# A change to a kernel

A Trainium2 kernel in raw Bass for eight cores. Each change is traced through the code before it is run; then its result is given, and at the end why.

## The inputs

From the reference program:

~~~python
kernel_name = 'mk_recurrent_d1_jaxref_1024_2a0748'
def setup_inputs(seed: int = 0):
    np.random.seed(seed)
    _w = jnp.asarray
    def _L0_attn_setup():
        import math
        import jax, jax.numpy as jnp
        import numpy as np
        NUM_HEADS = 8
        ATTN_STD = np.array([1.0, 2.0, 4.0, 8.0, 1.0, 2.0, 4.0, 8.0], dtype=np.float32)
        ATTN_OFFSET = np.array([-1.0, -2.0, -4.0, -8.0, -1.0, -2.0, -4.0, -8.0], dtype=np.float32)
        def _gaussian_attn_weights(qlen, dtype):
            stds = jnp.asarray(ATTN_STD, dtype=dtype)[:, None, None]
            offs = jnp.asarray(ATTN_OFFSET, dtype=dtype)[:, None, None]
            q = jnp.arange(qlen, dtype=dtype)[None, :, None]
            k = jnp.arange(qlen, dtype=dtype)[None, None, :]
            dist = k - q - offs
            inv_norm = 1.0 / (stds * math.sqrt(2.0 * math.pi))
            return inv_norm * jnp.exp(-0.5 * (dist / stds) ** 2)
        key = jax.random.key(seed)
        k1, k2, k3 = jax.random.split(key, 3)
        B, L, D = (2, 2048, 1024)
        values = jax.random.normal(k1, (B, L, D), dtype=jnp.float32)
        input_weights = 0.02 * jax.random.normal(k2, (D, D), dtype=jnp.float32)
        output_weight = 0.02 * jax.random.normal(k3, (D, D), dtype=jnp.float32)
        return {'values': values, 'input_weights': input_weights, 'output_weight': output_weight}
    _L0_attn_in = _L0_attn_setup()
    def _L0_ffn_setup():
        import jax, jax.numpy as jnp
        import numpy as np
        NUM_EXPERTS = 8
        HIDDEN = 1024
        FFN = 4096
        BATCH = 2
        SEQ = 2048
        key = jax.random.key(seed)
        k_x, k_g, k_u, k_d = jax.random.split(key, 4)
        scale_in = 1.0 / np.sqrt(HIDDEN)
        scale_mid = 1.0 / np.sqrt(FFN)
        return {'hidden_states': jax.random.normal(k_x, (BATCH, SEQ, HIDDEN), dtype=jnp.float32), 'Wg': jax.random.normal(k_g, (NUM_EXPERTS, HIDDEN, FFN), dtype=jnp.float32) * scale_in, 'Wu': jax.random.normal(k_u, (NUM_EXPERTS, HIDDEN, FFN), dtype=jnp.float32) * scale_in, 'Wd': jax.random.normal(k_d, (NUM_EXPERTS, FFN, HIDDEN), dtype=jnp.float32) * scale_mid}
    _L0_ffn_in = _L0_ffn_setup()
    _d = {
        "L0_attn_values": _L0_attn_in["values"],
        "L0_attn_input_weights": _L0_attn_in["input_weights"],
        "L0_attn_output_weight": _L0_attn_in["output_weight"],
        "L0_ffn_Wg": _L0_ffn_in["Wg"],
        "L0_ffn_Wu": _L0_ffn_in["Wu"],
        "L0_ffn_Wd": _L0_ffn_in["Wd"],
    }
    _x0 = _d["L0_attn_values"]
    _d["L0_attn_values"] = jax.random.normal(jax.random.fold_in(jax.random.key(seed), 1), (2, 8192, 1024), dtype=_x0.dtype)
    del _x0
    return _d
~~~

## The kernel

This version passes the check below.

~~~python
import numpy as np
from contextlib import ExitStack
import concourse.bass as bass
import concourse.mybir as mybir
from concourse.bass_utils import run_bass_kernel_spmd
F32 = mybir.dt.float32
F16 = mybir.dt.float16
BF16 = mybir.dt.bfloat16
I32 = mybir.dt.int32
AF = mybir.ActivationFunctionType
ALU = mybir.AluOpType
D = 1024
JC = 8
F = 4096
E = 8
R = 2048
HALO = 128
NT = (R + 2 * HALO) // 128
NM = R // 128
QB = 4
NH = 8
NS = 4
LO = [14, 28, 54, 108]
HI = [144, 160, 190, 252]
PW = [LO[s] + HI[s] for s in range(NS)]
PO = [sum(PW[:s]) for s in range(NS)]
A11, A12, A22, S1, S2, S3, S4 = range(7)
B11, B21, B22, T3, T1, T2, T4 = range(7)
PRODUCTS = [("a", A11, B11, True), ("c", S3, T3, True), ("a", S2, T2, False), ("b", A12, B21, True),
            ("a", S1, T1, False), ("c", A22, T4, False), ("a", S4, B22, False)]
C_BLOCKS = ((0, 0), (1, 1), (1, 0))
GPC = 4
NP = 2
NG = E * F // 256
NQ = NG // GPC
LAST = NP * NG + 2 * NP * NQ - 1
NGU = 4
NHS = GPC + 1
UNITS = []
for _c in range(NP * NQ):
    UNITS.append(("U", _c // NQ, _c % NQ, 0))
    if _c:
        UNITS += [("D", (_c - 1) // NQ, (_c - 1) % NQ, _j) for _j in range(2)]
    UNITS += [("U", _c // NQ, _c % NQ, _g) for _g in range(1, GPC)]
UNITS += [("D", NP - 1, NQ - 1, _j) for _j in range(2)]
AT = {_u: _k for _k, _u in enumerate(UNITS)}
N_U, N_AF, N_PL = [0], [0], [0]
for _u in UNITS:
    N_U.append(N_U[-1] + (_u[0] == "U"))
    N_AF.append(N_AF[-1] + (1 if _u[0] == "U" else 2))
    N_PL.append(N_PL[-1] + (3 if _u[0] == "U" else 6))
FINALS = []
_k = AT["D", 0, NQ - 1, 1]
for _f, (_after, _who, _send) in enumerate([(_k, "V", _k + 1), (_k, "V", _k + 1), (_k + 1, "V", _k + 2),
                                            (_k + 1, "G", _k + 1), (_k + 2, "G", _k + 2), (_k + 3, "G", _k + 3),
                                            (_k + 4, "G", _k + 4), (_k + 4, "V", _k + 4)]):
    FINALS.append((0, 2 * (_f // 4) + _f % 2 + 4 * (_f % 4 // 2), AT["D", 0, NQ - 1, _f // 4], _after, _who, _send))
_k = AT["D", NP - 1, NQ - 1, 1]
for _f, _who in enumerate(["VG", "VG", "VG", "VG", "VG", "VP", "VP", "VP"]):
    FINALS.append((1, 2 * (_f // 4) + _f % 2 + 4 * (_f % 4 // 2), AT["D", 1, NQ - 1, _f // 4], _k, _who, None))
F1 = 8
N_FV = [2 * sum("V" in t[4] for t in FINALS[:_f + 1]) for _f in range(16)]
N_FG = [2 * sum("G" in t[4] for t in FINALS[:_f + 1]) for _f in range(16)]
FB = [0, 1, 0, 1, 0, 1, 2, 3, 4, 5, 0, 1, 2, 3, 4, 5]
V_ORDER = [("T", 0), ("T", 1), ("V", 0, 0, 0), ("T", 2), ("V", 1, 0, 0), ("V", 2, 0, 0)]
V_ORDER += [("V", _i, 0, 1) for _i in range(3)] + [("V", _i, 1, 0) for _i in range(3)]
V_ORDER += [("T", 3), ("V", 3, 0, None)] + [("V", _i, 1, 1) for _i in range(3)]
V_ORDER += [("T", 4), ("V", 3, 1, None), ("T", 5)]
for _i in range(4, NT):
    V_ORDER.append(("V", _i, 0, None))
    if _i + 2 < NT:
        V_ORDER.append(("T", _i + 2))
    V_ORDER.append(("V", _i, 1, None))
V_BANK, V_FREE = {}, {}
_last = [_t[1:3] for _t in V_ORDER if _t[0] == "V" and _t[3] != 0]
for _t in V_ORDER:
    if _t[0] == "V" and _t[1:3] not in V_BANK:
        _n = len(V_BANK)
        V_FREE[_t[1:3]] = _last.index(list(V_BANK)[_n - 6]) + 1 if _n >= 6 else 0
        V_BANK[_t[1:3]] = _n % 6
class Mem:
    pass
def group(unit):
    return unit[1] * NG + unit[2] * GPC + unit[3]
def chunk(unit):
    return unit[1] * NQ + unit[2]
def finals_after(k, who):
    return [f for f, t in enumerate(FINALS) if t[3] == k and who in t[4]]
def att_cols(qb, h, kt):
    s = h % NS
    k0 = 128 * kt - 512 * qb
    a, b = max(0, k0 - LO[s]), min(512, k0 + HI[s])
    return a, b, PO[s] + a - (k0 - LO[s])
def pool_program(nc, m):
    g = nc.gpsimd
    g.dma_start(m.wiT[:, 0, :, :], m.wi_h[0]).then_inc(m.s_wi[0], 16)
    g.memset(m.ident[:, :], 0.0).then_inc(m.s_const, 1)
    g.wait_ge(m.s_const, 1)
    g.affine_select(out=m.ident[:, :], in_=m.ident[:, :], compare_op=ALU.not_equal, fill=1.0, base=0,
                    pattern=[[-1, 128]], channel_multiplier=1).then_inc(m.s_const, 1)
    g.memset(m.eps_c[:, :], 1e-5).then_inc(m.s_const, 1)
    g.iota(m.io_i[:, :], pattern=[[-1, PW[3]]], base=LO[3], channel_multiplier=1).then_inc(m.s_io, 1)
    g.wait_ge(m.s_io, 1)
    g.tensor_copy(m.io_f[:, :], m.io_i[:, :]).then_inc(m.s_io, 1)
    for iq in range(1, 4):
        g.wait_ge(m.s_x[iq - 1], 16)
        g.dma_start(m.wiT[:, iq, :, :], m.wi_h[iq]).then_inc(m.s_wi[iq], 16)
    g.wait_ge(m.s_xn, NT - 1)
    g.dma_start(m.woT[:, :, :], m.wo_h[:, :, :]).then_inc(m.s_wo, 16)
    def load_gu(n):
        g.dma_start(m.gu_raw(n), m.wgu_h[n % NG]).then_inc(m.s_gu[n % NGU], 16)
    def load_wd(n):
        for r in (T3, B11, B22, B21):
            g.dma_start(m.wd(r), m.wd_h[n % NQ, r]).then_inc(m.s_wd[r], 16)
    g.wait_ge(m.s_xn, NT)
    g.wait_ge(m.s_tp, NT)
    load_gu(0)
    load_gu(1)
    g.wait_ge(m.s_v, 2 * NT)
    load_wd(0)
    g.wait_ge(m.s_s, NM)
    load_gu(2)
    load_gu(3)
    def final_product(f):
        t = FINALS[f][1]
        g.wait_ge(m.s_fl[m.place(f)], m.landed(f))
        for dh in range(2):
            cols = slice(512 * dh, 512 * (dh + 1))
            y = m.g_sb[:, t, cols]
            g.wait_ge(m.s_fs, 2 * f + dh + 1)
            g.tensor_tensor(y, y, m.sf(f)[:, cols], op=ALU.mult).then_inc(m.s_fg, 1)
    def send(f):
        ps, t, _, _, who, _ = FINALS[f]
        r0 = 1024 * ps + 128 * t
        if f == 0:
            g.wait_ge(m.s_pre, 16 * 8)
        if who == "G":
            g.wait_ge(m.s_fg, N_FG[f])
        else:
            g.wait_ge(m.s_fv, N_FV[f])
        g.dma_start(m.out_h[r0:r0 + 128, :], m.g_sb[:, t, :], accum_op=ALU.add).then_inc(m.s_out[f % 4], 16)
    def final_sum(f):
        t = FINALS[f][1]
        g.wait_ge(m.s_fl[m.place(f)], m.landed(f))
        for dh in range(2):
            cols = slice(512 * dh, 512 * (dh + 1))
            y = m.g_sb[:, t, cols]
            g.wait_ge(m.s_fv, N_FV[f] - 1 + dh)
            g.tensor_tensor(y, y, m.xf(f)[:, cols], op=ALU.add).then_inc(m.s_fg, 1)
    for k, unit in enumerate(UNITS):
        if unit[0] == "U":
            n = group(unit)
            if n == 2:
                for b in range(4):
                    g.wait_ge(m.s_sst[b], 16 * (NM // 4))
            for i, (blk, tg, tu) in enumerate(((A11, 0, 1), (A22, 2, 3), (S3, 4, 5))):
                g.wait_ge(m.s_sl, 4 * N_U[k] + i + 1)
                g.wait_ge(m.s_c, 6 * k + 2 * i + 2)
                g.tensor_tensor(m.H(blk, n), m.tmp[:, tg, :], m.tmp[:, tu, :], op=ALU.mult).then_inc(m.s_pl, 1)
            if n + NGU < NP * NG:
                g.wait_ge(m.s_pr, 14 * (k + 1))
                load_gu(n + NGU)
        else:
            first = unit[2] == 0
            if first and unit[1]:
                for b in range(4):
                    g.wait_ge(m.s_out[b], 16 * (unit[3] + 1))
            for i, (th, dh) in enumerate(C_BLOCKS):
                for x in range(2):
                    y = m.g_sb[:, 4 * th + 2 * unit[3] + x, 512 * dh:512 * (dh + 1)]
                    if k == LAST:
                        g.wait_ge(m.s_sn, 6 * k + 2 * i + x + 1)
                    else:
                        g.wait_ge(m.s_c, 6 * k + 2 * i + x + 1)
                    if first:
                        g.tensor_copy(y, m.tmp[:, 2 * i + x, :]).then_inc(m.s_pl, 1)
                    else:
                        g.tensor_tensor(y, y, m.tmp[:, 2 * i + x, :], op=ALU.add).then_inc(m.s_pl, 1)
            if unit[3] == 1 and chunk(unit) + 1 < NP * NQ:
                g.wait_ge(m.s_pr, 14 * (k + 1))
                load_wd(chunk(unit) + 1)
        for f, t in enumerate(FINALS):
            if t[3] == k and t[4] == "G":
                final_product(f)
            elif t[3] == k and t[4] == "VG":
                final_sum(f)
            if t[5] == k:
                send(f)
def sync_program(nc, m):
    s = nc.sync
    for i in range(NT):
        if i >= 4:
            s.wait_ge(m.s_xn, i - 3)
        s.dma_start(m.x_t[:, i % 4, :], m.x_h[128 * i:128 * (i + 1), :]).then_inc(m.s_x[i % 4], 16)
    for t in range(NM):
        s.wait_ge(m.s_se, t + 1)
        s.dma_start(m.s_h[128 * t:128 * (t + 1), :], m.s_st(t)).then_inc(m.s_sst[t % 4], 16)
    for b in range(4):
        s.wait_ge(m.s_sst[b], 16 * (NM // 4))
    for t in range(8):
        s.wait_ge(m.s_pr, 14 * (20 + 4 * t))
        s.dma_start(m.out_h[128 * t:128 * (t + 1), :],
                    m.x_h[HALO + 128 * t:HALO + 128 * (t + 1), :]).then_inc(m.s_pre, 16)
    s.wait_ge(m.s_pr, 14 * (AT["U", 0, NQ - 1, GPC - 1] + 1))
    for f in range(16):
        r0 = 1024 * FINALS[f][0] + 128 * FINALS[f][1]
        if 4 <= f < F1:
            s.wait_ge(m.s_out[f - 4], 16)
        elif f == F1:
            for b in range(4):
                s.wait_ge(m.s_out[b], 32)
        elif f >= F1 + 2:
            s.wait_ge(m.s_pr, 14 * (AT["U", NP - 1, NQ - 1, min(f - F1 - 2, GPC - 1)] + 1))
        s.dma_start(m.sf(f), m.s_h[r0:r0 + 128, :]).then_inc(m.s_fl[m.place(f)], 16)
        if f >= F1:
            s.dma_start(m.xf(f), m.x_h[HALO + r0:HALO + r0 + 128, :]).then_inc(m.s_fl[m.place(f)], 16)
    def store(f, halves):
        ps, t, _, _, who, _ = FINALS[f]
        r0 = 1024 * ps + 128 * t
        for i in range(halves):
            cols = slice(D // halves * i, D // halves * (i + 1))
            if "G" in who:
                s.wait_ge(m.s_fg, N_FG[f] - (halves - 1 - i))
            else:
                s.wait_ge(m.s_fv, N_FV[f] - (halves - 1 - i))
            s.dma_start(m.out_h[r0:r0 + 128, cols], m.g_sb[:, t, cols]).then_inc(m.s_out[4], 16)
    for f, halves in ((8, 1), (9, 1), (10, 1), (11, 1), (13, 1), (12, 2), (14, 2), (15, 2)):
        store(f, halves)
    for b in range(4):
        s.wait_ge(m.s_out[b], 32)
    s.wait_ge(m.s_out[4], 16 * 11)
def act_program(nc, m):
    a = nc.scalar
    def table(s):
        std = float(2 ** s)
        inv_norm = 1.0 / (std * np.sqrt(2.0 * np.pi))
        o = LO[3] - LO[s]
        if s == 0:
            a.wait_ge(m.s_io, 2)
        else:
            a.wait_ge(m.s_pt, 3 * s)
        a.activation(m.ptmp[:, 0:PW[s]], m.io_f[:, o:o + PW[s]], AF.Square,
                     bias=1.0, scale=1.0 / std).then_inc(m.s_pt, 1)
        a.wait_ge(m.s_pt, 3 * s + 1)
        a.activation(m.ptmp[:, 0:PW[s]], m.ptmp[:, 0:PW[s]], AF.Exp, scale=-0.5).then_inc(m.s_pt, 1)
        a.wait_ge(m.s_pt, 3 * s + 2)
        a.mul(m.ptab[:, PO[s]:PO[s] + PW[s]], m.ptmp[:, 0:PW[s]], inv_norm).then_inc(m.s_pt, 1)
    def sqrt(i):
        a.wait_ge(m.s_ag, i + 1)
        a.activation(m.st(i)[:, 2:3], m.st(i)[:, 1:2], AF.Sqrt,
                     bias=m.eps_c[:, 0:1], scale=1.0).then_inc(m.s_sq, 1)
    a.wait_ge(m.s_const, 3)
    a.activation(m.ptmp[:, 0:1], m.eps_c[:, 0:1], AF.Sqrt)
    n_sq, v = 0, 0
    for item in V_ORDER:
        if item[0] == "T":
            i = item[1]
            while n_sq < min(NT, i + 2):
                sqrt(n_sq)
                n_sq += 1
            a.wait_ge(m.s_tp, i + 1)
            a.activation(m.xT_tile(i), m.bank_16(6 + i % 2).rearrange("p (a f) -> p a f", a=JC),
                         AF.Copy).then_inc(m.s_xT, 1)
            if i == NT - 1:
                table(0)
                table(1)
        elif item[3] != 0:
            _, i, ih, _ = item
            a.wait_ge(m.s_v, v + 1)
            a.activation(m.vtok(i)[:, 512 * ih:512 * (ih + 1)], m.bank(V_BANK[i, ih]), AF.Copy).then_inc(m.s_vt, 1)
            v += 1
            if (i, ih) == (NT - 2, 1):
                table(2)
    table(3)
    for b in range(0, NH * QB, 2):
        h, qb = b % NH, b // NH
        a.wait_ge(m.s_at, b + 1)
        a.activation(m.attT[:, h, 512 * qb:512 * (qb + 1)], m.bank(b % 4), AF.Copy).then_inc(m.s_ae[0], 1)
    for t in range(NM):
        a.wait_ge(m.s_s, t + 1)
        if t >= 4:
            a.wait_ge(m.s_sst[t % 4], 16 * (t // 4))
        a.activation(m.s_st(t), m.bank(4 + 2 * (t % 2), 1024), AF.Copy).then_inc(m.s_se, 1)
    def final_silu(f, dh):
        t, k = FINALS[f][1], FINALS[f][2]
        x, i = t % 2, [[0, None], [2, 1]][t // 4][dh]
        if i is None:
            a.wait_ge(m.s_af, N_AF[k] + x + 1)
        elif k == LAST:
            a.wait_ge(m.s_c, 6 * k + 2 * i + x + 1)
        else:
            a.wait_ge(m.s_pl, N_PL[k] + 2 * i + x + 1)
        y = m.g_sb[:, t, 512 * dh:512 * (dh + 1)]
        if f < F1:
            a.activation(y, y, AF.Silu).then_inc(m.s_fs, 1)
            return
        q = 2 * (f - F1) + dh
        users = [r for r in range(q) if FB[r] == FB[q]]
        if users:
            a.wait_ge(m.s_fv, N_FV[F1 - 1] + users[-1] + 1)
        elif FB[q] >= 2:
            a.wait_ge(m.s_c, 6 * LAST + (2 if FB[q] < 4 else 6))
        a.activation(m.fb(q), y, AF.Silu).then_inc(m.s_fs, 1)
    for k, unit in enumerate(UNITS):
        if k == LAST:
            a.wait_ge(m.s_af, N_AF[k])
            final_silu(F1, 0)
            final_silu(F1, 1)
        for i, bank in enumerate((m.a, m.c, m.a)):
            for x in range(2):
                if k:
                    step = i + 1 if UNITS[k - 1][0] == "U" else 2 * i + x + 1
                    a.wait_ge(m.s_pl, N_PL[k - 1] + step)
                    if 2 * i + x == 2 and UNITS[k - 1][0] == "U":
                        a.wait_ge(m.s_af, N_AF[k])
                a.wait_ge(m.s_pr, 14 * k + 2 * i + x + 1)
                a.activation(m.tmp[:, 2 * i + x, :], bank(k, x), AF.Copy).then_inc(m.s_sn, 1)
            if k == LAST and i < 2:
                final_silu(F1 + 1, i)
        if unit[0] == "U":
            for i in range(3):
                a.wait_ge(m.s_c, 6 * k + 2 * i + 1)
                a.activation(m.tmp[:, 2 * i, :], m.tmp[:, 2 * i, :], AF.Silu).then_inc(m.s_sl, 1)
            a.wait_ge(m.s_pr, 14 * k + 13)
            a.wait_ge(m.s_pl, N_PL[k] + 2)
            a.activation(m.tmp[:, 2, :], m.a(k, 0), AF.Silu).then_inc(m.s_sl, 1)
        for f, t in enumerate(FINALS):
            if t[3] == k and f not in (F1, F1 + 1):
                final_silu(f, 0)
                final_silu(f, 1)
def dve_program(nc, m):
    v = nc.vector
    def stats(i):
        v.wait_ge(m.s_x[i % 4], 16 * (i // 4 + 1))
        v.bn_stats(m.st(i)[:, 4:10], m.x_t[:, i % 4, 0:512]).then_inc(m.s_bn, 1)
        v.bn_stats(m.st(i)[:, 10:16], m.x_t[:, i % 4, 512:1024]).then_inc(m.s_bn, 1)
        v.wait_ge(m.s_bn, 2 * i + 2)
        v.bn_aggr(m.st(i)[:, 0:2], m.st(i)[:, 4:16]).then_inc(m.s_ag, 1)
    for i in range(NT):
        if i < 7:
            stats(i)
        if 6 <= i < NT - 1:
            stats(i + 1)
        v.wait_ge(m.s_sq, i + 1)
        v.reciprocal(m.st(i)[:, 3:4], m.st(i)[:, 2:3]).then_inc(m.s_rc, 1)
        v.wait_ge(m.s_rc, i + 1)
        if i >= 2:
            v.wait_ge(m.s_tp, i - 1)
        v.tensor_scalar(m.xn_b[:, i % 2, :], m.x_t[:, i % 4, :], m.st(i)[:, 0:1], m.st(i)[:, 3:4],
                        op0=ALU.subtract, op1=ALU.mult).then_inc(m.s_xn, 1)
    for b in range(1, NH * QB, 2):
        h, qb = b % NH, b // NH
        v.wait_ge(m.s_at, b + 1)
        v.tensor_copy(m.attT[:, h, 512 * qb:512 * (qb + 1)], m.bank(b % 4)).then_inc(m.s_ae[1], 1)
    def x_sum(r, ps):
        a21 = m.xT[:, ps, 0:4, 512:1024]
        if r == S1:
            v.tensor_tensor(m.X(S1, ps), a21, m.X(A22, ps), op=ALU.add).then_inc(m.s_xs, 1)
        elif r == S3:
            v.wait_ge(m.s_xs, 4 * ps + 1)
            v.tensor_tensor(m.X(S3, ps), m.X(A11, ps), a21, op=ALU.subtract).then_inc(m.s_xs, 1)
        elif r == S2:
            v.wait_ge(m.s_xs, 4 * ps + 1)
            v.tensor_tensor(m.X(S2, ps), m.X(S1, ps), m.X(A11, ps), op=ALU.subtract).then_inc(m.s_xs, 1)
        else:
            v.wait_ge(m.s_xs, 4 * ps + 3)
            v.tensor_tensor(m.X(S4, ps), m.X(A12, ps), m.X(S2, ps), op=ALU.subtract).then_inc(m.s_xs, 1)
    def gu_sums(n):
        w = lambda r: m.gu_sb[:, n % NGU, 1024 * r:1024 * (r + 1)]
        v.wait_ge(m.s_gu[n % NGU], 16 * (n // NGU + 1))
        v.tensor_tensor(w(T1), w(T3), w(B11), op=ALU.subtract).then_inc(m.s_cg, 1)
        v.wait_ge(m.s_cg, 4 * n + 1)
        v.tensor_tensor(w(T3), w(B22), w(T3), op=ALU.subtract).then_inc(m.s_cg, 1)
        v.tensor_tensor(w(T2), w(B22), w(T1), op=ALU.subtract).then_inc(m.s_cg, 1)
        v.wait_ge(m.s_cg, 4 * n + 3)
        v.tensor_tensor(w(T4), w(B21), w(T2), op=ALU.subtract).then_inc(m.s_cg, 1)
    def wd_sums(n, half):
        if half == 0:
            for r in (T3, B11, B22, B21):
                v.wait_ge(m.s_wd[r], 16 * (n + 1))
            v.tensor_tensor(m.wd(T1), m.wd(T3), m.wd(B11), op=ALU.subtract).then_inc(m.s_cw, 1)
            v.wait_ge(m.s_cw, 4 * n + 1)
            v.tensor_tensor(m.wd(T3), m.wd(B22), m.wd(T3), op=ALU.subtract).then_inc(m.s_cw, 1)
        else:
            v.tensor_tensor(m.wd(T2), m.wd(B22), m.wd(T1), op=ALU.subtract).then_inc(m.s_cw, 1)
            v.wait_ge(m.s_cw, 4 * n + 3)
            v.tensor_tensor(m.wd(T4), m.wd(B21), m.wd(T2), op=ALU.subtract).then_inc(m.s_cw, 1)
    v.wait_ge(m.s_at, NH * QB)
    for r in (S1, S3, S2, S4):
        x_sum(r, 0)
    gu_sums(0)
    gu_sums(1)
    def final_sums(f):
        t, who = FINALS[f][1], FINALS[f][4]
        v.wait_ge(m.s_fl[m.place(f)], m.landed(f))
        col = [slice(0, 512), slice(512, 1024)]
        y = [m.g_sb[:, t, c] for c in col]
        g = y if f < F1 else [m.fb(2 * (f - F1) + dh) for dh in range(2)]
        for dh in range(2):
            v.wait_ge(m.s_fs, 2 * f + dh + 1)
            if who == "VP":
                v.tensor_tensor(g[dh], g[dh], m.sf(f)[:, col[dh]], op=ALU.mult).then_inc(m.s_fx, 1)
            else:
                v.tensor_tensor(y[dh], g[dh], m.sf(f)[:, col[dh]], op=ALU.mult).then_inc(m.s_fv, 1)
        if who == "VP":
            n = 2 * sum(u[4] == "VP" for u in FINALS[:f])
            for dh in range(2):
                v.wait_ge(m.s_fx, n + dh + 1)
                v.tensor_tensor(y[dh], g[dh], m.xf(f)[:, col[dh]], op=ALU.add).then_inc(m.s_fv, 1)
    for k, unit in enumerate(UNITS):
        if k == LAST:
            final_sums(F1)
            final_sums(F1 + 1)
        if unit == ("U", NP - 1, NQ - 1, GPC - 1):
            wd_sums(chunk(unit), 1)
        turn = unit == ("U", 0, NQ - 1, GPC - 1)
        for i, bank in enumerate((m.b, m.a, m.c)):
            for x in range(2):
                if k < LAST:
                    t = m.tmp[:, 2 * i + x, :]
                    v.wait_ge(m.s_sn, 6 * k + 2 * i + x + 1)
                else:
                    th, dh = C_BLOCKS[i]
                    t = m.g_sb[:, 4 * th + 2 * unit[3] + x, 512 * dh:512 * (dh + 1)]
                    v.wait_ge(m.s_pl, N_PL[k] + 2 * i + x + 1)
                v.wait_ge(m.s_pr, 14 * k + 7 + 2 * i + x)
                v.tensor_tensor(t, t, bank(k, x), op=ALU.add).then_inc(m.s_c, 1)
            if turn:
                v.wait_ge(m.s_pr, 14 * k + 10)
                x_sum((S1, S3, S2)[i], 1)
        if turn:
            v.wait_ge(m.s_pr, 14 * (k + 1))
            x_sum(S4, 1)
        if unit[0] == "U":
            n = group(unit)
            if n == 2:
                for b in range(4):
                    v.wait_ge(m.s_sst[b], 16 * (NM // 4))
            nu = N_U[k]
            v.wait_ge(m.s_sl, 4 * nu + 4)
            v.wait_ge(m.s_pr, 14 * k + 14)
            v.tensor_tensor(m.H(A12, n), m.tmp[:, 2, :], m.a(k, 1), op=ALU.mult).then_inc(m.s_af, 1)
            v.wait_ge(m.s_pl, N_PL[k] + 3)
            v.tensor_tensor(m.H(S1, n), m.H(S3, n), m.H(A22, n), op=ALU.add).then_inc(m.s_hc, 1)
            v.wait_ge(m.s_hc, 4 * nu + 1)
            v.tensor_tensor(m.H(S3, n), m.H(A11, n), m.H(S3, n), op=ALU.subtract).then_inc(m.s_hc, 1)
            v.tensor_tensor(m.H(S2, n), m.H(S1, n), m.H(A11, n), op=ALU.subtract).then_inc(m.s_hc, 1)
            v.wait_ge(m.s_hc, 4 * nu + 3)
            v.wait_ge(m.s_af, N_AF[k + 1])
            v.tensor_tensor(m.H(S4, n), m.H(A12, n), m.H(S2, n), op=ALU.subtract).then_inc(m.s_hc, 1)
            if n + 2 < NP * NG:
                gu_sums(n + 2)
            if unit[3] == 2 or unit[3] == 3 and chunk(unit) + 1 < NP * NQ:
                wd_sums(chunk(unit), unit[3] - 2)
        else:
            if unit[2] == 0 and unit[1]:
                for b in range(4):
                    v.wait_ge(m.s_out[b], 16 * (unit[3] + 1))
            for x in range(2):
                y = m.g_sb[:, 2 * unit[3] + x, 512:1024]
                v.wait_ge(m.s_pr, 14 * k + 13 + x)
                if unit[2] == 0:
                    v.tensor_copy(y, m.a(k, x)).then_inc(m.s_af, 1)
                else:
                    v.tensor_tensor(y, y, m.a(k, x), op=ALU.add).then_inc(m.s_af, 1)
        for f in finals_after(k, "V"):
            if f not in (F1, F1 + 1):
                final_sums(f)
def pe_program(nc, m):
    p = nc.tensor
    for item in V_ORDER:
        if item[0] == "T":
            i = item[1]
            if i == 0:
                p.wait_ge(m.s_const, 2)
            p.wait_ge(m.s_xn, i + 1)
            if i >= 2:
                p.wait_ge(m.s_xT, i - 1)
            tb = m.bank_16(6 + i % 2)
            for jc in range(JC):
                inst = p.transpose(tb[:, 128 * jc:128 * (jc + 1)],
                                   m.xn_b[:, i % 2, 128 * jc:128 * (jc + 1)], m.ident[:, :])
            inst.then_inc(m.s_tp, 1)
        else:
            _, i, ih, part = item
            p.wait_ge(m.s_xT, i + 1)
            for iq in (2 * ih, 2 * ih + 1):
                if part in (None, iq - 2 * ih):
                    p.wait_ge(m.s_wi[iq], 16)
            if V_FREE[i, ih] and part != 1:
                p.wait_ge(m.s_vt, V_FREE[i, ih])
            out = m.bank(V_BANK[i, ih]).rearrange("p (q f) -> p q f", q=2)
            for jc in range(JC):
                if part is None:
                    inst = p.matmul(out, m.xT_tile(i)[:, jc, :], m.wiT[:, 2 * ih:2 * ih + 2, jc, :],
                                    start=(jc == 0), stop=(jc == JC - 1))
                else:
                    inst = p.matmul(out[:, part, :], m.xT_tile(i)[:, jc, :], m.wiT[:, 2 * ih + part, jc, :],
                                    start=(jc == 0), stop=(jc == JC - 1), skip_group_check=True)
            if part != 0:
                inst.then_inc(m.s_v, 1)
    p.wait_ge(m.s_vt, 2 * NT)
    for b in range(NH * QB):
        h, qb = b % NH, b // NH
        if b >= 4:
            p.wait_ge(m.s_ae[b % 2], (b - 4) // 2 + 1)
        if b < NS:
            p.wait_ge(m.s_pt, 3 * (b + 1))
        kts = range(4 * qb - 1, 4 * qb + 5)
        for kt in kts:
            c0, c1, o = att_cols(qb, h, kt)
            inst = p.matmul(m.bank(b % 4)[:, c0:c1], m.vtok(kt + 1)[:, 128 * h:128 * (h + 1)],
                            m.ptab[:, o:o + c1 - c0], start=(kt == kts[0]), stop=(kt == kts[-1]),
                            skip_group_check=True)
        inst.then_inc(m.s_at, 1)
    p.wait_ge(m.s_wo, 16)
    for t in range(NM):
        if t % 4 == 0:
            p.wait_ge(m.s_ae[0], 4 * (t // 4 + 1))
            p.wait_ge(m.s_ae[1], 4 * (t // 4 + 1))
        if t >= 2:
            p.wait_ge(m.s_se, t - 1)
        for ih in range(2):
            for jc in range(JC):
                inst = p.matmul(m.bank(4 + 2 * (t % 2) + ih), m.attT[:, jc, 128 * t:128 * (t + 1)],
                                m.woT[:, jc, 512 * ih:512 * (ih + 1)],
                                start=(jc == 0), stop=(jc == JC - 1))
        inst.then_inc(m.s_s, 1)
    for k, unit in enumerate(UNITS):
        if unit[0] == "U":
            p.wait_ge(m.s_cg, 4 * (group(unit) + 1))
        else:
            p.wait_ge(m.s_cw, 4 * (chunk(unit) + 1))
            u = AT["U", unit[1], unit[2], GPC - 1]
        for i, (where, ra, rb, start) in enumerate(PRODUCTS):
            for x in range(2):
                if unit[0] == "U" and ra >= S1:
                    p.wait_ge(m.s_xs, 4 * unit[1] + {S1: 1, S3: 2, S2: 3, S4: 4}[ra])
                elif unit[0] == "D" and ra >= S1:
                    p.wait_ge(m.s_hc, 4 * N_U[u] + {S1: 1, S3: 2, S2: 3, S4: 4}[ra])
                elif unit[0] == "D" and ra == A12:
                    p.wait_ge(m.s_af, N_AF[u + 1])
                elif unit[0] == "D":
                    p.wait_ge(m.s_pl, N_PL[u] + {A11: 1, A22: 2}[ra])
                if i == 0 and k >= 2:
                    if UNITS[k - 2][0] == "D":
                        p.wait_ge(m.s_af, N_AF[k - 2] + x + 1)
                    elif x == 0:
                        p.wait_ge(m.s_sl, 4 * N_U[k - 2] + 4)
                    else:
                        p.wait_ge(m.s_af, N_AF[k - 1])
                elif i == 1 and k == 0:
                    p.wait_ge(m.s_se, NM)
                elif i == 1:
                    p.wait_ge(m.s_c, 6 * (k - 1) + 5 + x)
                elif i == 2:
                    p.wait_ge(m.s_sn, 6 * k + 1 + x)
                elif i == 3 and k:
                    p.wait_ge(m.s_c, 6 * (k - 1) + 1 + x)
                elif i == 4:
                    p.wait_ge(m.s_sn, 6 * k + 5 + x)
                elif i == 5:
                    p.wait_ge(m.s_sn, 6 * k + 3 + x)
                elif i == 6:
                    p.wait_ge(m.s_c, 6 * k + 3 + x)
                out = (m.a if where == "a" else m.b if where == "b" else m.c)(k, x)
                for kt in range(4):
                    if unit[0] == "U":
                        n = group(unit)
                        lhs = m.gu(n, rb, x, kt)
                        rhs = m.X(ra, unit[1])[:, kt, :]
                    else:
                        j = 2 * unit[3] + x
                        lhs = m.H(ra, GPC * chunk(unit) + kt)[:, 128 * j:128 * (j + 1)]
                        rhs = m.wd(rb)[:, 512 * kt:512 * (kt + 1)]
                    inst = p.matmul(out, lhs, rhs, start=(start and kt == 0), stop=(kt == 3),
                                    skip_group_check=True)
                inst.then_inc(m.s_pr, 1)
def build_program():
    nc = bass.Bass("TRN2", target_bir_lowering=False)
    m = Mem()
    m.x_h = nc.dram_tensor("x", [NT * 128, D], F32, kind="ExternalInput")
    m.wi_h = nc.dram_tensor("wiT", [4, 128, JC, 256], F32, kind="ExternalInput")
    m.wo_h = nc.dram_tensor("woT", [128, JC, D], F32, kind="ExternalInput")
    m.wgu_h = nc.dram_tensor("wgu", [NG, 128, 4 * 1024], F32, kind="ExternalInput")
    m.wd_h = nc.dram_tensor("wd", [NQ, 4, 128, 2048], F32, kind="ExternalInput")
    m.out_h = nc.dram_tensor("out", [R, D], F32, kind="ExternalOutput")
    m.s_h = nc.dram_tensor("s_spill", [R, D], F32, kind="Internal")
    with ExitStack() as es:
        def sbuf(name, shape, dt):
            return es.enter_context(nc.sbuf_tensor(name, shape, dt))
        def sem(name):
            return es.enter_context(nc.semaphore(name))
        m.xT = sbuf("xnT", [128, NP, JC, 1024], F16)
        xs = sbuf("x_sums", [128, 3, 4, 512], F16)
        x_at = {S1: 0, S2: 1, S4: 2}
        def x_op(r, ps):
            if r in x_at:
                return xs[:, x_at[r], :, :]
            k0 = 4 if r in (A12, A22) else 0
            c0 = 0 if r in (A11, A12) else 512
            return m.xT[:, ps, k0:k0 + 4, c0:c0 + 512]
        m.X = x_op
        m.g_sb = sbuf("g_sb", [128, 8, D], F32)
        h_sb = sbuf("h_sb", [128, NHS, 7, 512], BF16)
        m.H = lambda r, n: h_sb[:, n % NHS, r, :]
        wd_sb = sbuf("wd_sb", [128, 7, 2048], BF16)
        m.wd = lambda r: wd_sb[:, r, :]
        m.gu_sb = sbuf("gu_sb", [128, NGU, 7 * 1024], BF16)
        m.gu_raw = lambda n: m.gu_sb[:, n % NGU, 0:4096]
        m.gu = lambda n, r, x, kt: m.gu_sb[:, n % NGU, 1024 * r + 512 * x + 128 * kt:
                                           1024 * r + 512 * x + 128 * kt + 128]
        m.tmp = sbuf("tmp", [128, 6, 512], F32)
        stat = sbuf("stat", [128, 4, 16], F32)
        m.st = lambda i: stat[:, i % 4, :]
        m.ident = sbuf("ident", [128, 128], F16)
        m.eps_c = sbuf("eps_c", [128, 1], F32)
        m.attT = m.g_sb[:, :, :].rearrange("p a b -> p (a b)").bitcast(BF16).rearrange("p (a f) -> p a f", a=JC)
        h_flat = h_sb[:, :, :, :].rearrange("p a b c -> p (a b c)")
        wd_flat = wd_sb[:, :, :].rearrange("p a b -> p (a b)")
        m.wiT = wd_flat[:, 0:8192].rearrange("p (q a f) -> p q a f", q=4, a=JC)
        m.vtok = lambda i: h_flat[:, D * i:D * (i + 1)] if i < 15 else wd_flat[:, 8192 + D * (i - 15):8192 + D * (i - 14)]
        s_st = h_flat[:, 7168:15360].bitcast(F32)
        m.s_st = lambda t: s_st[:, D * (t % 4):D * (t % 4) + D]
        gu_flat = m.gu_sb[:, :, :].rearrange("p a b -> p (a b)")
        m.x_t = gu_flat[:, 0:8192].bitcast(F32).rearrange("p (a f) -> p a f", a=4)
        m.xn_b = gu_flat[:, 8192:10240].bitcast(F16).rearrange("p (a f) -> p a f", a=2)
        m.woT = gu_flat[:, 14336:22528].rearrange("p (a f) -> p a f", a=JC)
        xs_flat = xs[:, :, :, :].rearrange("p a b c -> p (a b c)")
        xTh = xs_flat[:, 0:2048].rearrange("p (a b c) -> p a b c", a=2, b=JC)
        m.ptab = xs_flat[:, 2048:2048 + sum(PW)].bitcast(BF16)
        pt_w = xs_flat[:, 3072:3072 + 6 * PW[3]].bitcast(F32)
        m.io_f, m.ptmp = pt_w[:, 0:PW[3]], pt_w[:, PW[3]:2 * PW[3]]
        m.io_i = pt_w[:, 2 * PW[3]:3 * PW[3]].bitcast(I32)
        m.xT_tile = lambda i: (m.xT[:, (i - 1) // 8, :, 128 * ((i - 1) % 8):128 * ((i - 1) % 8) + 128]
                               if 0 < i < NT - 1 else xTh[:, 0 if i == 0 else 1, :, :])
        fin = m.xT[:, :, :, :].rearrange("p s a b -> p (s a b)").bitcast(F32)
        def final_at(f, xs01):
            if f < F1:
                return fin[:, D * (f % 4):D * (f % 4) + D]
            if f in (8, 9, 14, 15):
                o = 2048 * {8: 0, 9: 1, 14: 2, 15: 3}[f] + D * xs01
                return fin[:, o:o + D]
            slot = (NP * NG + f - F1 - 2 - GPC) % NGU
            return m.gu_sb[:, slot, 2048 * xs01:2048 * xs01 + 2048].bitcast(F32)
        m.place = lambda f: f % 4 if f < F1 else f - 4
        m.landed = lambda f: 16 * (f // 4 + 1) if f < F1 else 32
        m.sf = lambda f: final_at(f, 0)
        m.xf = lambda f: final_at(f, 1)
        psum = es.enter_context(nc.psum_tensor("psum", [128, 4096], F32))
        psum_16 = psum[:, :].bitcast(F16)
        m.bank = lambda i, w=512: psum[:, 512 * i:512 * i + w]
        m.bank_16 = lambda i: psum_16[:, 1024 * i:1024 * (i + 1)]
        m.a = lambda k, x: m.bank(2 * (k % 2) + x)
        m.b = lambda k, x: m.bank(4 + x)
        m.c = lambda k, x: m.bank(6 + x)
        m.fb = lambda q: m.bank(FB[q] + 2 if FB[q] >= 2 else 2 * ((LAST + 1) % 2) + FB[q])
        m.s_const, m.s_io, m.s_pt = sem("s_const"), sem("s_io"), sem("s_pt")
        m.s_x = [sem(f"s_x{i}") for i in range(4)]
        m.s_bn, m.s_ag, m.s_sq, m.s_rc = sem("s_bn"), sem("s_ag"), sem("s_sq"), sem("s_rc")
        m.s_xn, m.s_tp, m.s_xT = sem("s_xn"), sem("s_tp"), sem("s_xT")
        m.s_wi, m.s_wo = [sem(f"s_wi{i}") for i in range(4)], sem("s_wo")
        m.s_v, m.s_vt = sem("s_v"), sem("s_vt")
        m.s_at, m.s_ae = sem("s_at"), [sem("s_ae0"), sem("s_ae1")]
        m.s_s, m.s_se = sem("s_s"), sem("s_se")
        m.s_sst = [sem(f"s_sst{i}") for i in range(4)]
        m.s_gu = [sem(f"s_gu{i}") for i in range(NGU)]
        m.s_wd = [sem(f"s_wd{i}") for i in range(4)]
        m.s_xs, m.s_cg, m.s_cw = sem("s_xs"), sem("s_cg"), sem("s_cw")
        m.s_pr = sem("s_pr")
        m.s_sn, m.s_c = sem("s_sn"), sem("s_c")
        m.s_sl, m.s_pl = sem("s_sl"), sem("s_pl")
        m.s_af, m.s_hc = sem("s_af"), sem("s_hc")
        m.s_fs, m.s_fx, m.s_fv, m.s_fg, m.s_pre = sem("s_fs"), sem("s_fx"), sem("s_fv"), sem("s_fg"), sem("s_pre")
        m.s_fl = [sem(f"s_fl{i}") for i in range(12)]
        m.s_out = [sem(f"s_out{i}") for i in range(5)]
        pool_program(nc, m)
        sync_program(nc, m)
        act_program(nc, m)
        dve_program(nc, m)
        pe_program(nc, m)
    nc.finalize()
    return nc
def kernel(L0_attn_values, L0_attn_input_weights, L0_attn_output_weight,
           L0_ffn_Wg, L0_ffn_Wu, L0_ffn_Wd):
    x = np.asarray(L0_attn_values, dtype=np.float32)
    wi = np.asarray(L0_attn_input_weights, dtype=np.float32)
    wo = np.asarray(L0_attn_output_weight, dtype=np.float32)
    wg = np.asarray(L0_ffn_Wg, dtype=np.float32)
    wu = np.asarray(L0_ffn_Wu, dtype=np.float32)
    wd = np.asarray(L0_ffn_Wd, dtype=np.float32)
    B, L, _ = x.shape
    wiT = np.ascontiguousarray(wi.T.reshape(JC, 128, 4, 256).transpose(2, 1, 0, 3))
    woT = np.ascontiguousarray(wo.T.reshape(JC, 128, D).transpose(1, 0, 2))
    wgu = np.empty((E, 16, 128, 4, 2, 4, 128), dtype=np.float32)
    for x01, w in enumerate((wg, wu)):
        w7 = w.reshape(E, 2, 4, 128, 16, 2, 128)
        for r, (rh, ch) in enumerate(((0, 0), (1, 0), (1, 1), (0, 1))):
            wgu[:, :, :, r, x01] = w7[:, rh, :, :, :, ch, :].transpose(0, 3, 2, 1, 4)
    wdp = np.empty((E, 4, 4, 128, 4, 512), dtype=np.float32)
    w7 = wd.reshape(E, 4, 4, 2, 128, 2, 512)
    for r, (rh, ch) in enumerate(((0, 0), (1, 0), (1, 1), (0, 1))):
        wdp[:, :, r] = w7[:, :, :, rh, :, ch, :].transpose(0, 1, 3, 2, 4)
    nc = build_program()
    in_maps = []
    for c in range(8):
        b, s0 = c // 4, (c % 4) * R
        xp = np.zeros((NT * 128, D), dtype=np.float32)
        lo, hi = max(0, s0 - HALO), min(L, s0 + R + HALO)
        xp[lo - (s0 - HALO):hi - (s0 - HALO)] = x[b, lo:hi]
        in_maps.append({"x": xp, "wiT": wiT, "woT": woT, "wgu": wgu.reshape(NG, 128, 4096),
                        "wd": wdp.reshape(NQ, 4, 128, 2048)})
    res = run_bass_kernel_spmd(nc, in_maps, core_ids=list(range(8)))
    out = np.empty((B, L, D), dtype=np.float32)
    for c in range(8):
        b, s0 = c // 4, (c % 4) * R
        out[b, s0:s0 + R] = res.results[c]["out"]
    return out
~~~

## The check

Each version is built for the chip and then run in the instruction-level simulator with its race detector on. The run must end, and the outputs must be finite and agree with the reference within bounds. A version can fail by a data race, a semaphore race, a deadlock, NaN or inf, wrong values, a read of memory that it has not written, or a refusal by the build. The simulator fills memory that was never written with NaN and refuses most reads of bytes that still belong to an earlier tile.

## Change 1, to the kernel above

~~~diff
--- before.py
+++ after.py
@@ -51,16 +51,25 @@
     N_PL.append(N_PL[-1] + (3 if _u[0] == "U" else 6))
 FINALS = []
 _k = AT["D", 0, NQ - 1, 1]
-for _f, (_after, _who, _send) in enumerate([(_k, "V", _k + 1), (_k, "V", _k + 1), (_k + 1, "V", _k + 2),
-                                            (_k + 1, "G", _k + 1), (_k + 2, "G", _k + 2), (_k + 3, "G", _k + 3),
-                                            (_k + 4, "G", _k + 4), (_k + 4, "V", _k + 4)]):
-    FINALS.append((0, 2 * (_f // 4) + _f % 2 + 4 * (_f % 4 // 2), AT["D", 0, NQ - 1, _f // 4], _after, _who, _send))
+for _f, (_after, _who, _send, _silu) in enumerate([
+        (_k, "V", _k + 1, _k), (_k + 1, "V", _k + 2, _k), (_k + 2, "V", _k + 3, _k), (_k + 1, "G", _k + 1, _k),
+        (_k + 2, "G", _k + 2, _k + 1), (_k + 3, "G", _k + 3, _k + 2), (_k + 3, "V", _k + 4, _k + 2),
+        (_k + 4, "V", _k + 4, _k + 3)]):
+    FINALS.append((0, 2 * (_f // 4) + _f % 2 + 4 * (_f % 4 // 2), AT["D", 0, NQ - 1, _f // 4], _after, _who, _send,
+                   _silu))
 _k = AT["D", NP - 1, NQ - 1, 1]
 for _f, _who in enumerate(["VG", "VG", "VG", "VG", "VG", "VP", "VP", "VP"]):
-    FINALS.append((1, 2 * (_f // 4) + _f % 2 + 4 * (_f % 4 // 2), AT["D", 1, NQ - 1, _f // 4], _k, _who, None))
+    FINALS.append((1, 2 * (_f // 4) + _f % 2 + 4 * (_f % 4 // 2), AT["D", 1, NQ - 1, _f // 4], _k, _who, None, _k))
 F1 = 8
 N_FV = [2 * sum("V" in t[4] for t in FINALS[:_f + 1]) for _f in range(16)]
 N_FG = [2 * sum("G" in t[4] for t in FINALS[:_f + 1]) for _f in range(16)]
+T_AFTER = {AT["U", 0, 0, _g]: _g + 2 for _g in range(3)}
+for _c in range(1, NP * NQ):
+    _ps, _q = _c // NQ, _c % NQ
+    for _n, _u in enumerate((("U", _ps, _q, 0), ("D", (_c - 1) // NQ, (_c - 1) % NQ, 0),
+                             ("D", (_c - 1) // NQ, (_c - 1) % NQ, 1), ("U", _ps, _q, 1))):
+        if GPC * _c + 1 + _n < NP * NG:
+            T_AFTER[AT[_u]] = GPC * _c + 1 + _n
 FB = [0, 1, 0, 1, 0, 1, 2, 3, 4, 5, 0, 1, 2, 3, 4, 5]
 V_ORDER = [("T", 0), ("T", 1), ("V", 0, 0, 0), ("T", 2), ("V", 1, 0, 0), ("V", 2, 0, 0)]
 V_ORDER += [("V", _i, 0, 1) for _i in range(3)] + [("V", _i, 1, 0) for _i in range(3)]
@@ -130,7 +139,7 @@
             g.wait_ge(m.s_fs, 2 * f + dh + 1)
             g.tensor_tensor(y, y, m.sf(f)[:, cols], op=ALU.mult).then_inc(m.s_fg, 1)
     def send(f):
-        ps, t, _, _, who, _ = FINALS[f]
+        ps, t, _, _, who, _, _ = FINALS[f]
         r0 = 1024 * ps + 128 * t
         if f == 0:
             g.wait_ge(m.s_pre, 16 * 8)
@@ -138,7 +147,7 @@
             g.wait_ge(m.s_fg, N_FG[f])
         else:
             g.wait_ge(m.s_fv, N_FV[f])
-        g.dma_start(m.out_h[r0:r0 + 128, :], m.g_sb[:, t, :], accum_op=ALU.add).then_inc(m.s_out[f % 4], 16)
+        g.dma_start(m.out_h[r0:r0 + 128, :], m.g_sb[:, t, :], accum_op=ALU.add).then_inc(m.s_out[f], 16)
     def final_sum(f):
         t = FINALS[f][1]
         g.wait_ge(m.s_fl[m.place(f)], m.landed(f))
@@ -157,6 +166,9 @@
                 g.wait_ge(m.s_sl, 4 * N_U[k] + i + 1)
                 g.wait_ge(m.s_c, 6 * k + 2 * i + 2)
                 g.tensor_tensor(m.H(blk, n), m.tmp[:, tg, :], m.tmp[:, tu, :], op=ALU.mult).then_inc(m.s_pl, 1)
+            for f in finals_after(k, "G"):
+                if f < F1:
+                    final_product(f)
             if n + NGU < NP * NG:
                 g.wait_ge(m.s_pr, 14 * (k + 1))
                 load_gu(n + NGU)
@@ -164,7 +176,7 @@
             first = unit[2] == 0
             if first and unit[1]:
                 for b in range(4):
-                    g.wait_ge(m.s_out[b], 16 * (unit[3] + 1))
+                    g.wait_ge(m.s_out[4 * unit[3] + b], 16)
             for i, (th, dh) in enumerate(C_BLOCKS):
                 for x in range(2):
                     y = m.g_sb[:, 4 * th + 2 * unit[3] + x, 512 * dh:512 * (dh + 1)]
@@ -180,9 +192,7 @@
                 g.wait_ge(m.s_pr, 14 * (k + 1))
                 load_wd(chunk(unit) + 1)
         for f, t in enumerate(FINALS):
-            if t[3] == k and t[4] == "G":
-                final_product(f)
-            elif t[3] == k and t[4] == "VG":
+            if t[3] == k and t[4] == "VG":
                 final_sum(f)
             if t[5] == k:
                 send(f)
@@ -205,17 +215,20 @@
     for f in range(16):
         r0 = 1024 * FINALS[f][0] + 128 * FINALS[f][1]
         if 4 <= f < F1:
-            s.wait_ge(m.s_out[f - 4], 16)
+            if FINALS[f - 4][4] == "G":
+                s.wait_ge(m.s_fg, N_FG[f - 4])
+            else:
+                s.wait_ge(m.s_fv, N_FV[f - 4])
         elif f == F1:
-            for b in range(4):
-                s.wait_ge(m.s_out[b], 32)
+            for b in range(F1):
+                s.wait_ge(m.s_out[b], 16)
         elif f >= F1 + 2:
             s.wait_ge(m.s_pr, 14 * (AT["U", NP - 1, NQ - 1, min(f - F1 - 2, GPC - 1)] + 1))
         s.dma_start(m.sf(f), m.s_h[r0:r0 + 128, :]).then_inc(m.s_fl[m.place(f)], 16)
         if f >= F1:
             s.dma_start(m.xf(f), m.x_h[HALO + r0:HALO + r0 + 128, :]).then_inc(m.s_fl[m.place(f)], 16)
     def store(f, halves):
-        ps, t, _, _, who, _ = FINALS[f]
+        ps, t, _, _, who, _, _ = FINALS[f]
         r0 = 1024 * ps + 128 * t
         for i in range(halves):
             cols = slice(D // halves * i, D // halves * (i + 1))
@@ -223,12 +236,12 @@
                 s.wait_ge(m.s_fg, N_FG[f] - (halves - 1 - i))
             else:
                 s.wait_ge(m.s_fv, N_FV[f] - (halves - 1 - i))
-            s.dma_start(m.out_h[r0:r0 + 128, cols], m.g_sb[:, t, cols]).then_inc(m.s_out[4], 16)
+            s.dma_start(m.out_h[r0:r0 + 128, cols], m.g_sb[:, t, cols]).then_inc(m.s_out[8], 16)
     for f, halves in ((8, 1), (9, 1), (10, 1), (11, 1), (13, 1), (12, 2), (14, 2), (15, 2)):
         store(f, halves)
-    for b in range(4):
-        s.wait_ge(m.s_out[b], 32)
-    s.wait_ge(m.s_out[4], 16 * 11)
+    for b in range(F1):
+        s.wait_ge(m.s_out[b], 16)
+    s.wait_ge(m.s_out[8], 16 * 11)
 def act_program(nc, m):
     a = nc.scalar
     def table(s):
@@ -325,7 +338,7 @@
             a.wait_ge(m.s_pl, N_PL[k] + 2)
             a.activation(m.tmp[:, 2, :], m.a(k, 0), AF.Silu).then_inc(m.s_sl, 1)
         for f, t in enumerate(FINALS):
-            if t[3] == k and f not in (F1, F1 + 1):
+            if t[6] == k and f not in (F1, F1 + 1):
                 final_silu(f, 0)
                 final_silu(f, 1)
 def dve_program(nc, m):
@@ -353,17 +366,16 @@
         v.wait_ge(m.s_at, b + 1)
         v.tensor_copy(m.attT[:, h, 512 * qb:512 * (qb + 1)], m.bank(b % 4)).then_inc(m.s_ae[1], 1)
     def x_sum(r, ps):
-        a21 = m.xT[:, ps, 0:4, 512:1024]
-        if r == S1:
-            v.tensor_tensor(m.X(S1, ps), a21, m.X(A22, ps), op=ALU.add).then_inc(m.s_xs, 1)
-        elif r == S3:
-            v.wait_ge(m.s_xs, 4 * ps + 1)
-            v.tensor_tensor(m.X(S3, ps), m.X(A11, ps), a21, op=ALU.subtract).then_inc(m.s_xs, 1)
+        if r == S3:
+            v.tensor_tensor(m.X(S3, ps), m.X(A11, ps), m.X(S3, ps), op=ALU.subtract).then_inc(m.s_xs, 1)
         elif r == S2:
             v.wait_ge(m.s_xs, 4 * ps + 1)
-            v.tensor_tensor(m.X(S2, ps), m.X(S1, ps), m.X(A11, ps), op=ALU.subtract).then_inc(m.s_xs, 1)
-        else:
-            v.wait_ge(m.s_xs, 4 * ps + 3)
+            v.tensor_tensor(m.X(S2, ps), m.X(A22, ps), m.X(S3, ps), op=ALU.subtract).then_inc(m.s_xs, 1)
+        elif r == S1:
+            v.wait_ge(m.s_xs, 4 * ps + 2)
+            v.tensor_tensor(m.X(S1, ps), m.X(A11, ps), m.X(S2, ps), op=ALU.add).then_inc(m.s_xs, 1)
+        else:
+            v.wait_ge(m.s_xs, 4 * ps + 2)
             v.tensor_tensor(m.X(S4, ps), m.X(A12, ps), m.X(S2, ps), op=ALU.subtract).then_inc(m.s_xs, 1)
     def gu_sums(n):
         w = lambda r: m.gu_sb[:, n % NGU, 1024 * r:1024 * (r + 1)]
@@ -386,10 +398,11 @@
             v.wait_ge(m.s_cw, 4 * n + 3)
             v.tensor_tensor(m.wd(T4), m.wd(B21), m.wd(T2), op=ALU.subtract).then_inc(m.s_cw, 1)
     v.wait_ge(m.s_at, NH * QB)
-    for r in (S1, S3, S2, S4):
+    for r in (S3, S2, S1, S4):
         x_sum(r, 0)
     gu_sums(0)
     gu_sums(1)
+    x_sum(S3, 1)
     def final_sums(f):
         t, who = FINALS[f][1], FINALS[f][4]
         v.wait_ge(m.s_fl[m.place(f)], m.landed(f))
@@ -425,12 +438,9 @@
                     v.wait_ge(m.s_pl, N_PL[k] + 2 * i + x + 1)
                 v.wait_ge(m.s_pr, 14 * k + 7 + 2 * i + x)
                 v.tensor_tensor(t, t, bank(k, x), op=ALU.add).then_inc(m.s_c, 1)
-            if turn:
-                v.wait_ge(m.s_pr, 14 * k + 10)
-                x_sum((S1, S3, S2)[i], 1)
-        if turn:
-            v.wait_ge(m.s_pr, 14 * (k + 1))
-            x_sum(S4, 1)
+            if turn and i == 0:
+                v.wait_ge(m.s_pr, 14 * k + 6)
+                x_sum(S2, 1)
         if unit[0] == "U":
             n = group(unit)
             if n == 2:
@@ -448,14 +458,17 @@
             v.wait_ge(m.s_hc, 4 * nu + 3)
             v.wait_ge(m.s_af, N_AF[k + 1])
             v.tensor_tensor(m.H(S4, n), m.H(A12, n), m.H(S2, n), op=ALU.subtract).then_inc(m.s_hc, 1)
-            if n + 2 < NP * NG:
-                gu_sums(n + 2)
+            if turn:
+                x_sum(S1, 1)
+                x_sum(S4, 1)
+            if k in T_AFTER:
+                gu_sums(T_AFTER[k])
             if unit[3] == 2 or unit[3] == 3 and chunk(unit) + 1 < NP * NQ:
                 wd_sums(chunk(unit), unit[3] - 2)
         else:
             if unit[2] == 0 and unit[1]:
                 for b in range(4):
-                    v.wait_ge(m.s_out[b], 16 * (unit[3] + 1))
+                    v.wait_ge(m.s_out[4 * unit[3] + b], 16)
             for x in range(2):
                 y = m.g_sb[:, 2 * unit[3] + x, 512:1024]
                 v.wait_ge(m.s_pr, 14 * k + 13 + x)
@@ -463,6 +476,8 @@
                     v.tensor_copy(y, m.a(k, x)).then_inc(m.s_af, 1)
                 else:
                     v.tensor_tensor(y, y, m.a(k, x), op=ALU.add).then_inc(m.s_af, 1)
+            if k in T_AFTER:
+                gu_sums(T_AFTER[k])
         for f in finals_after(k, "V"):
             if f not in (F1, F1 + 1):
                 final_sums(f)
@@ -535,7 +550,7 @@
         for i, (where, ra, rb, start) in enumerate(PRODUCTS):
             for x in range(2):
                 if unit[0] == "U" and ra >= S1:
-                    p.wait_ge(m.s_xs, 4 * unit[1] + {S1: 1, S3: 2, S2: 3, S4: 4}[ra])
+                    p.wait_ge(m.s_xs, 4 * unit[1] + {S3: 1, S2: 2, S1: 3, S4: 4}[ra])
                 elif unit[0] == "D" and ra >= S1:
                     p.wait_ge(m.s_hc, 4 * N_U[u] + {S1: 1, S3: 2, S2: 3, S4: 4}[ra])
                 elif unit[0] == "D" and ra == A12:
@@ -673,7 +688,7 @@
         m.s_af, m.s_hc = sem("s_af"), sem("s_hc")
         m.s_fs, m.s_fx, m.s_fv, m.s_fg, m.s_pre = sem("s_fs"), sem("s_fx"), sem("s_fv"), sem("s_fg"), sem("s_pre")
         m.s_fl = [sem(f"s_fl{i}") for i in range(12)]
-        m.s_out = [sem(f"s_out{i}") for i in range(5)]
+        m.s_out = [sem(f"s_out{i}") for i in range(9)]
         pool_program(nc, m)
         sync_program(nc, m)
         act_program(nc, m)
~~~

### Trace

1. The diff, hunk by hunk.
- `FINALS` gains a seventh field, the unit of the silu. Finals 0–7 get new after/who/send values. `T_AFTER` maps units to gate/up groups.
- `send`/`store` unpack seven fields; `send` increments `s_out[f]`.
- Pool: G products move into the U branch, before `load_gu`; the D branch waits on `s_out[4*unit[3]+b]`.
- Sync: loads of f=4..7 wait on `s_fg`/`s_fv`; F1 and the end wait on eight `s_out` at 16; stores use `s_out[8]`.
- ACT: silu placement uses `t[6]`.
- DVE: `x_sum` is rewritten in the order S3, S2, S1, S4, with S3 of pass 1 done early; `gu_sums` is placed by `T_AFTER`.
- PE: the `s_xs` map changes. `s_out` grows to nine semaphores.

2. Algebra and storage of `x_sum`. `x_at` has only S1, S2, S4, so `m.X(S3, ps)` falls to k0=0, c0=512, which is the A21 block of `xT`. The new S3 = A11 − A21 is written in place, element for element. S2 = A22 − S3 = A21+A22−A11; S1 = A11+S2 = A21+A22; S4 = A12−S2. These match the old forms. Rounding in fp16 moves by about one step, below the bf16 weights' error.

3. Counts of `s_xs`. DVE issue order is S3,S2,S1,S4 of pass 0 (1..4), S3 of pass 1 (5), then S2 (6), S1 (7), S4 (8) at the turn. PE waits on 4·ps + {S3:1,S2:2,S1:3,S4:4}: 1..4 and 5..8. Inside, S2 waits for 4ps+1, S1 and S4 for 4ps+2, each the count of its producer. The map agrees.

4. Does early S3 of pass 1 destroy something still read? It writes `xT[:,1,0:4,512:1024]`. Among `PRODUCTS`, A21 never appears, and `X(A11,1)`, A12, A22 lie elsewhere. The V matmuls that read these tiles finished before `v.wait_ge(m.s_at, NH * QB)`. No reader remains.

5. Pass-1 overwrites of xs. S2 shares slot 1 with pass 0's S2. In the turn unit product 2 reads S2 and ends at `s_pr` 14k+6; DVE waits for that, and has already waited for 14k+8. S1 (product 4) and S4 (product 6) end at 14k+10 and 14k+14; the removed waits were exactly those. The new calls stand after `v.wait_ge(m.s_pr, 14 * k + 14)` in the same U block, so both reads are over. Pass 1's first unit needs S1 at 7, which DVE supplies without needing that unit. Closed.

6. `T_AFTER` by hand. NG=128, NQ=32, 64 chunks. Start: groups 0, 1; then U(0,0..2) → 2,3,4. Chunk 1: U0 → 5, D0 → 6, D1 → 7, U1 → 8. Chunk 32: 129,130,131,132. Chunk 63: 253,254,255, and 256 is excluded. Every group comes once, in order, so `4 * n + 1` inside `gu_sums` still fits. Is each before its use? Group 5 runs in U(1,1), sums after U(1,0); 7 in U(1,3), sums after D1; 8 in U(2,0), sums after U(1,1). Yes.

7. Does an earlier sum wait for a load that depends on it? Load n is issued by Pool after group n−4. Sum 8 comes after group 5 and load 8 after group 4; sum 6 after D0 and load 6 after group 2; sum 131 after the D at `_k` and load 131 after group 127. All loads belong to earlier units. The T columns of a slot are rewritten only after `s_gu`, whose load waited for PE's `s_pr`. No cycle and no overwrite.

8. Finals of pass 0. With K the second D of chunk 31, K+1..K+3 are U(1,0,1..3) and K+4 is U(1,1,0). ACT silus: f0–3 at K, f4 at K+1, f5,f6 at K+2, f7 at K+3; f order is kept, so `2 * f + dh + 1` holds. DVE order is f0,f1,f2,f6,f7 at K,K+1,K+2,K+3,K+4: `N_FV` 2,4,6,8,10. Pool order is f3,f4,f5: `N_FG` 2,4,6. Later uses of `N_FV[F1-1]` follow the list. G products fall only on U units, so moving them there loses none.

9. Reuse of the four `sf` places. Load 4 waits `s_fv` 2, load 5 `s_fv` 4, load 6 `s_fv` 6, load 7 `s_fg` 2. Those increments sit on the multiplies that read places 0..3, so the read is done; the old wait on the send was longer than needed. The consumer's wait at 16 on `s_fl` precedes that increment, so the next 16 cannot disturb it. Timing: f4 is used at K+2, its load needs f0 at K; f5 at K+3 needs f1 at K+1; f6 on DVE at K+3 needs f2 at K+2. f7 at K+4 needs f3 at K+1. The chain moves forward.

10. Sends. f0 and f3 at K+1, f1 and f4 at K+2, f2 and f5 at K+3, f6 and f7 at K+4. Send 7 waits for `s_fv` 10, which DVE gives after K+4; DVE needs from Pool only that unit's three `s_pl`, and loads, issued before the send. No deadlock. The `s_pre` wait stands at f0, the first send issued.

11. `s_out`. The Trainium skill's DMA page warns that a semaphore shared by DMAs in flight can be filled by either one; f and f+4 formerly were separated by a sync wait, now gone, but each send owns its semaphore. D(1,0,0) rewrites tiles 0,1,4,5 = f0..3 and waits `s_out[0..3]`; D(1,0,1) rewrites 2,3,6,7 = f4..7 and waits `s_out[4..7]`, on both Pool and DVE. F1 loads over all four places wait for all eight. Stores give 5+6=11 increments on `s_out[8]`, matching `16 * 11`, waited once at the end.

12. New silu placement. `final_silu` of f4..f7 now trails D1 by a unit or more and still waits on `s_pl`/`s_af`; it touches only `g_sb` for f<8, so no PSUM bank is involved. For f≥8, `t[6]` equals the old `t[3]`. The operands of `x_sum` and of finals 0 to 7 stay fp16/fp32 in SBUF; with four added, the semaphores stay below the 256 on the core, of which some are reserved.

13. The riskiest access is the overwrite of S1 and S4 at the turn; `v.wait_ge(m.s_pr, 14 * k + 14)` closes it. The dropped send wait is covered by the multiply counts and separate `s_out`. No fault was found, so the forecast is a pass.

Verdict before the run: it passes the check (chance of passing: 90 in 100).

### Result

The version passed the check. It also gave the right result on a Trainium2 chip.

## Why change 1 passed

A near version failed with a semaphore race:

~~~text
SemaphoreRace: Pool (I-2500) waits for semaphore $165 s_out0 >= 16, which can be met by Pool (I-2442) (incremented it to 16) and also by Pool (I-2464) (incremented it to 32): on hardware the wait may pass after either.
~~~

From that version to this one:

~~~diff
--- before.py
+++ after.py
@@ -148,5 +148,5 @@
         else:
             g.wait_ge(m.s_fv, N_FV[f])
-        g.dma_start(m.out_h[r0:r0 + 128, :], m.g_sb[:, t, :], accum_op=ALU.add).then_inc(m.s_out[f % 4], 16)
+        g.dma_start(m.out_h[r0:r0 + 128, :], m.g_sb[:, t, :], accum_op=ALU.add).then_inc(m.s_out[f], 16)
     def final_sum(f):
         t = FINALS[f][1]
@@ -177,5 +177,5 @@
             if first and unit[1]:
                 for b in range(4):
-                    g.wait_ge(m.s_out[b], 16 * (unit[3] + 1))
+                    g.wait_ge(m.s_out[4 * unit[3] + b], 16)
             for i, (th, dh) in enumerate(C_BLOCKS):
                 for x in range(2):
@@ -221,6 +221,6 @@
                 s.wait_ge(m.s_fv, N_FV[f - 4])
         elif f == F1:
-            for b in range(4):
-                s.wait_ge(m.s_out[b], 32)
+            for b in range(F1):
+                s.wait_ge(m.s_out[b], 16)
         elif f >= F1 + 2:
             s.wait_ge(m.s_pr, 14 * (AT["U", NP - 1, NQ - 1, min(f - F1 - 2, GPC - 1)] + 1))
@@ -237,10 +237,10 @@
             else:
                 s.wait_ge(m.s_fv, N_FV[f] - (halves - 1 - i))
-            s.dma_start(m.out_h[r0:r0 + 128, cols], m.g_sb[:, t, cols]).then_inc(m.s_out[4], 16)
+            s.dma_start(m.out_h[r0:r0 + 128, cols], m.g_sb[:, t, cols]).then_inc(m.s_out[8], 16)
     for f, halves in ((8, 1), (9, 1), (10, 1), (11, 1), (13, 1), (12, 2), (14, 2), (15, 2)):
         store(f, halves)
-    for b in range(4):
-        s.wait_ge(m.s_out[b], 32)
-    s.wait_ge(m.s_out[4], 16 * 11)
+    for b in range(F1):
+        s.wait_ge(m.s_out[b], 16)
+    s.wait_ge(m.s_out[8], 16 * 11)
 def act_program(nc, m):
     a = nc.scalar
@@ -469,5 +469,5 @@
             if unit[2] == 0 and unit[1]:
                 for b in range(4):
-                    v.wait_ge(m.s_out[b], 16 * (unit[3] + 1))
+                    v.wait_ge(m.s_out[4 * unit[3] + b], 16)
             for x in range(2):
                 y = m.g_sb[:, 2 * unit[3] + x, 512:1024]
@@ -689,5 +689,5 @@
         m.s_fs, m.s_fx, m.s_fv, m.s_fg, m.s_pre = sem("s_fs"), sem("s_fx"), sem("s_fv"), sem("s_fg"), sem("s_pre")
         m.s_fl = [sem(f"s_fl{i}") for i in range(12)]
-        m.s_out = [sem(f"s_out{i}") for i in range(5)]
+        m.s_out = [sem(f"s_out{i}") for i in range(9)]
         pool_program(nc, m)
         sync_program(nc, m)
~~~

The place most likely to break was the loss of `s.wait_ge(m.s_out[f - 4], 16)` before the loads of finals 4 to 7. Besides guarding the `sf` place, it ordered each send: final 4 could not be loaded, multiplied and sent until send 0 had fully landed. Change 1 waits for the multiply instead (`s.wait_ge(m.s_fv, N_FV[f - 4])`), so sends 0 and 4 can both be in flight.

The near version kept `m.s_out[f % 4]`. Only sends 0 and 4 raise `s_out0`, so the message's I-2442 and I-2464 are those two, and I-2500 is the wait of D(1,0,0), `16 * (unit[3] + 1)` = 16, the only wait of Pool on `s_out0` at 16. Either send could meet it.

The deciding rule is in the message, and the Trainium skill's DMA page advises accordingly: one semaphore per in-flight slot, because one DMA's engine completions can fill another's count. Tile 0 of `g_sb` could then be rewritten while send 0 still reads it; no chip run of that harm is shown.

Here `m.s_out[f]` has one increment, and both `g.wait_ge(m.s_out[4 * unit[3] + b], 16)` and its DVE twin need that send. The kernel before the change shared the semaphore safely, through the removed sync wait.

The trace in hindsight. Step 1 overstates the diff, since among finals 0 to 7 only 1, 2 and 6 change their after, who or send values. Step 11 decided it: it named the removed sync wait, cited the rule on shared semaphores and matched tiles 0, 1, 4, 5 to sends 0..3 and 2, 3, 6, 7 to sends 4..7. Its 5+6=11 store increments recount correctly. Steps 5, 6, 8 and 9 also hold when recounted: `s_pr` 14k+6, 14k+10 and 14k+14, groups 2 to 255 once each, `N_FV` 2, 4, 6, 8, 10. Step 13 put the S1 and S4 overwrite first, though the near version's failure lay in the send semaphores, which that step names only second. Step 2 only estimates the fp16 rounding; the result shows that it stays within the bounds for these inputs.

To carry over. When a change replaces a wait on a DMA's completion by a wait on an earlier step, check whether the old wait also kept two DMAs on one semaphore apart; if so, and a wait counts only one of them while the other's increment is ordered neither after that wait nor after the increments it counted, one cure is to give each its own semaphore, with every waiter renamed to match.
